# A change to a kernel

A Trainium2 kernel in Tile for eight cores. Each change is traced through the code before it is run; then its result is given, and at the end why.

## The reference

~~~python
import numpy as np
import jax
import jax.numpy as jnp
def _softmax(x, axis=-1):
    return jax.nn.softmax(x, axis=axis)
def _gelu(x):
    return jax.nn.gelu(x, approximate=True)
def _silu(x):
    return jax.nn.silu(x)
def _sigmoid(x):
    return jax.nn.sigmoid(x)
def _layernorm(x, axis=-1, eps=1e-05):
    m = jnp.mean(x, axis=axis, keepdims=True)
    v = jnp.var(x, axis=axis, keepdims=True)
    return (x - m) / jnp.sqrt(v + eps)
def _scatter_add(tgt, idx, src, axis=0):
    return tgt.at[idx].add(src)
def _segment_sum(src, seg, n):
    return jax.ops.segment_sum(src, seg, n)
kernel_name = 'mk_macaron_d1_jaxref_r4_bfeb35'
def setup_float32(seed: int=0):
    np.random.seed(seed)
    _w = jnp.asarray
    def _L0_attn_setup():
        import jax, jax.numpy as jnp
        import numpy as np
        B, S, D = (4, 1024, 256)
        H = 16
        HD = D // H
        def feature_map(x):
            return jnp.exp(-jnp.square(x) * 0.5)
        key = jax.random.key(0)
        ks = jax.random.split(key, 9)
        s = 1.0 / np.sqrt(D)
        return {'x': jax.random.normal(ks[0], (B, S, D), dtype=jnp.float32), 'Wq': jax.random.normal(ks[1], (D, D), dtype=jnp.float32) * s, 'bq': jax.random.normal(ks[2], (D,), dtype=jnp.float32) * s, 'Wk': jax.random.normal(ks[3], (D, D), dtype=jnp.float32) * s, 'bk': jax.random.normal(ks[4], (D,), dtype=jnp.float32) * s, 'Wv': jax.random.normal(ks[5], (D, D), dtype=jnp.float32) * s, 'bv': jax.random.normal(ks[6], (D,), dtype=jnp.float32) * s, 'Wo': jax.random.normal(ks[7], (D, D), dtype=jnp.float32) * s, 'bo': jax.random.normal(ks[8], (D,), dtype=jnp.float32) * s}
    _L0_attn_in = _L0_attn_setup()
    def _L0_ffn_setup():
        import jax, jax.numpy as jnp
        import numpy as np
        CAPACITY_FACTOR = 1.25
        key = jax.random.key(0)
        k1, k2, k3, k4 = jax.random.split(key, 4)
        B, T, D, F, E = (4, 1024, 256, 1024, 8)
        s = 0.02
        return {'x': jax.random.normal(k1, (B, T, D), dtype=jnp.float32), 'wg': jax.random.normal(k2, (D, E), dtype=jnp.float32) * s, 'W1': jax.random.normal(k3, (E, D, F), dtype=jnp.float32) * s, 'b1': jnp.zeros((E, F), dtype=jnp.float32), 'W2': jax.random.normal(k4, (E, F, D), dtype=jnp.float32) * s, 'b2': jnp.zeros((E, D), dtype=jnp.float32)}
    _L0_ffn_in = _L0_ffn_setup()
    _d = {'L0_attn_x': _L0_attn_in['x'], 'L0_attn_Wq': _L0_attn_in['Wq'], 'L0_attn_bq': _L0_attn_in['bq'], 'L0_attn_Wk': _L0_attn_in['Wk'], 'L0_attn_bk': _L0_attn_in['bk'], 'L0_attn_Wv': _L0_attn_in['Wv'], 'L0_attn_bv': _L0_attn_in['bv'], 'L0_attn_Wo': _L0_attn_in['Wo'], 'L0_attn_bo': _L0_attn_in['bo'], 'L0_ffn_wg': _L0_ffn_in['wg'], 'L0_ffn_W1': _L0_ffn_in['W1'], 'L0_ffn_b1': _L0_ffn_in['b1'], 'L0_ffn_W2': _L0_ffn_in['W2'], 'L0_ffn_b2': _L0_ffn_in['b2']}
    _x0 = _d['L0_attn_x']
    _d['L0_attn_x'] = jax.random.normal(jax.random.fold_in(jax.random.key(0), 1), (8, 512, 256), dtype=_x0.dtype)
    del _x0
    return _d
def reference_float32(L0_attn_x, L0_attn_Wq, L0_attn_bq, L0_attn_Wk, L0_attn_bk, L0_attn_Wv, L0_attn_bv, L0_attn_Wo, L0_attn_bo, L0_ffn_wg, L0_ffn_W1, L0_ffn_b1, L0_ffn_W2, L0_ffn_b2):
    def _L0_attn_ref(x, Wq, bq, Wk, bk, Wv, bv, Wo, bo):
        import jax, jax.numpy as jnp
        import numpy as np
        B, S, D = (4, 1024, 256)
        H = 16
        HD = D // H
        def feature_map(x):
            return jnp.exp(-jnp.square(x) * 0.5)
        b, s, _ = x.shape
        q = feature_map((x @ Wq + bq).reshape(b, s, H, HD))
        k = feature_map((x @ Wk + bk).reshape(b, s, H, HD))
        v = (x @ Wv + bv).reshape(b, s, H, HD)
        coeff = jnp.sum(q * k, axis=-1, keepdims=True)
        qkv = coeff * v
        out = qkv.reshape(b, s, H * HD)
        return out @ Wo + bo
    def _L0_ffn_ref(x, wg, W1, b1, W2, b2):
        import jax, jax.numpy as jnp
        import numpy as np
        CAPACITY_FACTOR = 1.25
        B, T, D = x.shape
        E = wg.shape[1]
        N = B * T
        capacity = int(N / E * CAPACITY_FACTOR) + 1
        xf = x.reshape(N, D)
        logits = xf @ wg
        scores = jax.nn.softmax(logits, axis=-1)
        top1 = jnp.argmax(scores, axis=-1)
        combine_w = jnp.take_along_axis(scores, top1[:, None], axis=1)[:, 0]
        oh = jax.nn.one_hot(top1, E, dtype=jnp.int32)
        rank = jnp.take_along_axis(jnp.cumsum(oh, axis=0), top1[:, None], axis=1)[:, 0] - 1
        valid = rank < capacity
        trash = E * capacity
        slot = jnp.where(valid, top1 * capacity + rank, trash)
        buf = jnp.zeros((E * capacity + 1, D), dtype=x.dtype).at[slot].set(xf)
        eb = buf[:E * capacity].reshape(E, capacity, D)
        h = jax.nn.gelu(jnp.einsum('ecd,edf->ecf', eb, W1) + b1[:, None, :], approximate=False)
        y = jnp.einsum('ecf,efd->ecd', h, W2) + b2[:, None, :]
        yf = y.reshape(E * capacity, D)
        gathered = yf[jnp.minimum(slot, E * capacity - 1)]
        out_flat = jnp.where(valid[:, None], gathered, 0.0) * combine_w[:, None]
        return out_flat.reshape(B, T, D)
    x = L0_attn_x
    x = x + 0.5 * _L0_ffn_ref(_layernorm(x, axis=-1), L0_ffn_wg, L0_ffn_W1, L0_ffn_b1, L0_ffn_W2, L0_ffn_b2)
    x = x + _L0_attn_ref(_layernorm(x, axis=-1), L0_attn_Wq, L0_attn_bq, L0_attn_Wk, L0_attn_bk, L0_attn_Wv, L0_attn_bv, L0_attn_Wo, L0_attn_bo)
    x = x + 0.5 * _L0_ffn_ref(_layernorm(x, axis=-1), L0_ffn_wg, L0_ffn_W1, L0_ffn_b1, L0_ffn_W2, L0_ffn_b2)
    return x
_drawn_inputs = setup_float32
def setup_float32(seed=0):
    import zlib
    import numpy as np
    out = dict(_drawn_inputs(seed))
    spreads = {'L0_ffn_b1': (0.0, 0.8), 'L0_ffn_b2': (0.0, 0.776)}
    factors = {'L0_attn_bq': 5.461,
     'L0_attn_bk': 5.699,
     'L0_attn_bo': 7.665,
     'L0_ffn_wg': 3.876,
     'L0_ffn_W1': 5.173,
     'L0_ffn_W2': 4.786}
    for name, (base, spread) in spreads.items():
        noise = np.random.default_rng([zlib.crc32(name.encode()), seed]).standard_normal(out[name].shape)
        drawn = base * np.exp(spread * noise) if base else spread * noise
        out[name] = jnp.asarray(drawn.astype(out[name].dtype))
    for name, factor in factors.items():
        out[name] = (out[name] * factor).astype(out[name].dtype)
    return out
def setup_inputs():
    return {k: jnp.asarray(v).astype(jnp.bfloat16) for k, v in setup_float32(0).items()}
def reference(**inputs):
    out = reference_float32(**{k: v.astype(jnp.float32) for k, v in inputs.items()})
    return jax.tree.map(lambda v: v.astype(jnp.bfloat16), out)
~~~

## The kernel

This version passes the check below. Parts that the changes do not touch are left out, as marked.

~~~python
from concourse import bass, mybir
from concourse.replica_groups import get_dma_mask_from_physical, logical_to_physical_core_id
from concourse.libnrt import PhysicalAddress
F32 = mybir.dt.float32
BF = mybir.dt.bfloat16
FP = mybir.dt.float16
I32 = mybir.dt.int32
ACT = mybir.ActivationFunctionType
ALU = mybir.AluOpType
AX = mybir.AxisListType
ENG = mybir.EngineType
E, D, F, T, NT, CAP = 8, 256, 1024, 512, 4, 641
W = 512
NB = 3
WF = 160
# ... lines 16 to 19 left out
    return {"L0_attn_x": (("core_a", "core_b", "hbm"), None, None)}
def kernel(tc, ins, outs):
    nc = tc.nc
    x = ins["L0_attn_x"]
    out = outs[0]
    PE, SC, V, G = nc.tensor, nc.scalar, nc.vector, nc.gpsimd
    with (
# ... lines 27 to 48 stand in the diff
        V.memset(ones2[:], 1.0)
        ones = ones2[:, 0:128]
        brow = cp.tile([128, 4, D], BF, name="brow")
        V.memset(brow[:].rearrange("p a b -> p (a b)").bitcast(F32), 0.0)
        w1_sb = [cp.tile([128, 2, F], BF, name=f"w1_{e}") for e in range(E)]
        w2_sb = [cp.tile([128, 8, D], BF, name=f"w2_{e}") for e in range(E)]
        wa = {n: cp.tile([128, 2, D], BF, name="wa_" + n) for n in "qkvo"}
# ... lines 56 to 79 left out
        G.affine_select(out=idf[:], in_=ones, pattern=[[-1, 128]], compare_op=ALU.is_equal,
                        fill=0.0, base=0, channel_multiplier=1)
        desc = cp.tile([128, 1, E], F32, name="desc")
        G.iota(desc[:, 0, :], pattern=[[-1, E]], base=E, channel_multiplier=0, allow_small_or_imprecise_dtypes=True)
        tri = cp.tile([128, 128], FP, name="tri")
        G.affine_select(out=tri[:], in_=ones, pattern=[[1, 128]], compare_op=ALU.is_gt,
                        fill=0.0, base=0, channel_multiplier=-1)
# ... lines 87 to 94 left out
        iota = cp.tile([128, E, W], FP, name="iota")
        G.iota(iota[:, :, 0:WF], pattern=[[W, E], [1, WF]], base=-2048, channel_multiplier=0,
               allow_small_or_imprecise_dtypes=True)
        tri8 = cp.tile([128, 8, 8], F32, name="tri8")
        G.affine_select(out=tri8[:], in_=ones2[:, 0:64].rearrange("p (a b) -> p a b", b=8),
                        pattern=[[1, 8], [-1, 8]], compare_op=ALU.is_gt, fill=0.0, base=0, channel_multiplier=0)
        ysta = wk.tile([128, E, 2, W], BF, name="ysta")
        G.memset(ysta[:].bitcast(F32), 0.0)
        idb = cp.tile([128, 128], BF, name="idb")
        V.tensor_copy(out=idb[:], in_=idf[:])
        yc = wk.tile([128, 2, 2 * W], BF, name="yc")
        pid = G.partition_id()
        sreg = {"pe": [PE.shape_register(i) for i in range(32)],
                "act": [SC.shape_register(i) for i in range(32)],
                "dve": [V.shape_register(i) for i in range(32)]}
        def bc(ap, shape):
            return ap.to_broadcast(shape)
# ... lines 112 to 114 left out
        SH = [128, NT, E]
# ... lines 116 to 118 left out
        def route(lg, rstd, L):
            R = {}
            mx = wk.tile([128, NT, 1], F32, name=f"mx{L}")
# ... lines 122 to 127 left out
            oh = wk.tile(SH, FP, name=f"oh{L}")
            V.tensor_tensor(out=oh[:], in0=bc(desc[:], SH), in1=bc(m2[:], SH), op=ALU.is_equal)
            step = wk.tile(SH, FP, name=f"step{L}")
            V.tensor_tensor(out=step[:], in0=bc(desc[:], SH), in1=bc(m2[:], SH), op=ALU.is_lt)
            pr = bank([128, 1 + NT, E], F32, f"pr{L}")
            if L == 2:
                keep_warm(5, bank([128, D], F32, "warm2")[:])
            pst_ = bank([128, 1, E], F32, f"pstep{L}")
            for t in range(NT):
                PE.matmul(pr[:, 0, :], lhsT=ones, rhs=oh[:, t, :], start=(t == 0), stop=(t == NT - 1),
                          skip_group_check=True)
            for t in range(NT):
# ... lines 140 to 149 stand in the diff
            V.tensor_reduce(out=ob[:], in_=obase[:], axis=AX.X, op=ALU.add)
            lc = wk.tile(SH, F32, name=f"lc{L}")
            V.tensor_tensor(out=lc[:], in0=lg, in1=bc(mx[:], SH), op=ALU.subtract)
            cnt = wk.tile([1, E], I32, name=f"cnt{L}")
            V.tensor_scalar(out=cnt[:], in0=pr[0:1, 0, :], scalar1=1.0, scalar2=None, op0=ALU.max)
            ohs = wk.tile(SH, F32, name=f"ohs{L}")
            V.tensor_tensor(out=ohs[:], in0=pr[:, 1 : 1 + NT, :], in1=oh[:], op=ALU.mult)
            xw = wk.tile([1, 1], I32, name=f"xw{L}")
            V.tensor_reduce(out=xw[:], in_=pr[0:1, 0, :], axis=AX.X, op=ALU.max)
            rk = wk.tile([128, NT], F32, name=f"rk{L}")
            V.tensor_reduce(out=rk[:], in_=ohs[:], axis=AX.X, op=ALU.add)
            slot = wk.tile([128, NT], F32, name=f"slot{L}")
            sti = wk.tile([1, E], I32, name=f"sti{L}")
            ts = wk.tile([128, 2, E], F32, name=f"ts{L}")
            V.tensor_tensor(out=lc[:], in0=lc[:], in1=bc(rstd[:].unsqueeze(2), SH), op=ALU.mult)
            V.tensor_tensor(out=slot[:], in0=rk[:], in1=ob[:], op=ALU.add)
            V.tensor_copy(out=ts[:, 0, :], in_=pr[:, 0, :])
            V.tensor_copy(out=sti[:], in_=pst_[0:1, 0, :])
# ... lines 168 to 185 stand in the diff
            SC.preload_act_table(ACT.Gelu)
        def ptiles(L):
            return [(wk.tile([128, 5, W], BF, name=f"Pa{L}_{t}", tag=f"Pa{t}"),
                     wk.tile([128, 3, W], BF, name=f"Pb{L}_{t}", tag=f"Pb{t}")) for t in range(NT)]
        def pslice(P, t, es):
            return P[t][0][:, es, :] if es.stop <= 5 else P[t][1][:, es.start - 5 : es.stop - 5, :]
        def onehot(R, P, scale, es, ts=range(NT), eng=V):
            for t in ts:
# ... lines 194 to 204 stand in the diff
                           allow_small_or_imprecise_dtypes=True)
                    for t in range(NT):
                        kw = dict(scalar2=scale[:, t : t + 1], op1=ALU.mult) if scale is not None else dict(scalar2=None)
                        for es in (slice(0, 5), slice(5, 8)):
                            G.tensor_scalar(out=pslice(P, t, es)[:, :, lo:hi], in0=iota[:, es, lo:hi],
                                            scalar1=R["slot"][:, t : t + 1], op0=ALU.is_equal, **kw)
# ... lines 211 to 218 stand in the diff
                inc = cc.remote_dma_broadcast_einops(allc[:], ts[:, 0, :], remote_sem=recv,
                                                     repeat="R p f -> S p R f")
                cc.wait_inc(recv, inc, acquire=[allc[:]])
            R["allc"] = allc
        def capacity(R, L):
            mc = wk.tile([128, 8, E], F32, name=f"mc{L}")
# ... lines 225 to 230 stand in the diff
                G.tensor_tensor(out=sc2[:, :, 0:n], in0=sc2[:, :, 0:n], in1=sc2[:, :, n : 2 * n], op=ALU.add)
            gr = wk.tile([128, NT], F32, name=f"gr{L}")
            G.tensor_tensor(out=gr[:], in0=sc2[:, :, 0], in1=R["rk"][:], op=ALU.add)
            G.tensor_scalar(out=gr[:], in0=gr[:], scalar1=float(CAP), scalar2=0.5, op0=ALU.is_lt, op1=ALU.mult)
            cw = wk.tile([128, NT, 1], FP if L == 1 else F32, name=f"cw{L}")
# ... lines 236 to 262 stand in the diff
                eng.tensor_scalar(out=R["PT"][:, c, :], in0=R["cb"][:], scalar1=pcol[:, c : c + 1], scalar2=None,
                                  op0=ALU.is_equal)
        def cw_rows(R, L):
            R["cwb"] = row_of(R["cw"], f"cwb{L}")
        def weigh(R, cs):
            for c in cs:
                V.tensor_tensor(out=R["PT"][:, c, :], in0=R["PT"][:, c, :], in1=R["cwb"][:], op=ALU.mult)
        def experts(R, P, scale, xl, L, hooks):
            spe, sdv = sreg["pe"], sreg["dve"]
            sac, sac4 = sreg["act"][0:8], sreg["act"][8:16]
            xg, h, psx, psy = {}, {}, {}, {}
            hook = lambda *key: hooks.get(key, lambda: None)()
# ... lines 275 to 281 left out
            def gather_ev(j):
                e = ORDER[j]
                xg[e] = hp.tile([128, 2, W], BF, name=f"xg{L}_{e}", tag="xg", bufs=3)
# ... lines 285 to 287 left out
            def up(j, pr_):
                e = ORDER[j]
                if e not in h:
                    h[e] = hp.tile([128, 8, W], BF, name=f"h{L}_{e}", tag="h")
                    h[e, 1] = hp.tile([128, NB, W], FP, name=f"hb{L}_{e}", tag="hb")
                for f in (2 * pr_, 2 * pr_ + 1):
                    ps = fbank(f"psh{L}_{e}_{f}")
                    for k in range(2):
                        PE.matmul(ps[:].shape_from_register(spe[e]), lhsT=w1_sb[e][:, k, f * 128 : (f + 1) * 128],
                                  rhs=xg[e][:, k, :].shape_from_register(spe[e]), start=(k == 0), stop=(k == 1))
                    if f < NB:
                        V.tensor_scalar(out=h[e, 1][:, f, :].shape_from_register(sdv[e]),
                                        in0=ps[:].shape_from_register(sdv[e]), scalar1=b1c(e, f), scalar2=None,
                                        op0=ALU.add)
                    else:
                        SC.activation(out=h[e][:, f, :].shape_from_register(sac[e]),
                                      in_=ps[:].shape_from_register(sac[e]), func=ACT.Gelu, bias=b1c(e, f))
            def up_last(j):
                e = ORDER[j]
                SC.activation(out=h[e][:, 0:NB, :].shape_from_register(sac4[e]),
                              in_=h[e, 1][:].shape_from_register(sac4[e]), func=ACT.Gelu)
            def down(j, f):
                e = ORDER[j]
                if f == FO[0]:
                    psy[e] = [fbank(f"psy{L}_{e}_{k}") for k in range(2)]
                for k in range(2):
                    PE.matmul(psy[e][k][:].shape_from_register(spe[e]), lhsT=w2_sb[e][:, f, k::2],
                              rhs=h[e][:, f, :].shape_from_register(spe[e]), start=(f == FO[0]), stop=(f == FO[-1]))
            def down_ev(j):
                e = ORDER[j]
                last = j == E - 1
                for k in range(2):
                    dst = yc[:, k, 0:W] if last else ysta[:, e, k, :]
                    if last and k == 1:
                        SC.activation(out=dst.shape_from_register(sac[e]), in_=psy[e][k][:].shape_from_register(sac[e]),
                                      func=ACT.Identity, bias=b2c(e, k))
                    else:
                        V.tensor_scalar(out=dst.shape_from_register(sdv[e]), in0=psy[e][k][:].shape_from_register(sdv[e]),
                                        scalar1=b2c(e, k), scalar2=None, op0=ALU.add)
                if not last:
                    G.tensor_copy(out=yc[:, :, bass.ds(R["start"][e], WF)], in_=ysta[:, e, :, 0:WF])
                if j == E - 2:
                    with tc.If(R["nmax"] > WF):
                        for u in ORDER[:-1]:
                            G.tensor_copy(out=yc[:, :, bass.ds(R["start"][u], W)], in_=ysta[:, u, :, :])
# ... lines 333 to 339 stand in the diff
                keep_warm(5, bank([128, D], F32, "warm4")[:])
            onehot(R, P, scale, slice(2, 5), (0, 1))
            gather_ev(0)
            gather_ev(1)
            onehot(R, P, scale, slice(2, 5), (2,))
            up(0, PO[0])
            up(0, PO[1])
# ... lines 347 to 355 left out
            for e in range(E):
# ... lines 357 to 360 left out
                    down(e, FO[2 * i + 1])
                if e + 1 < E:
                    up_last(e + 1)
                if e + 3 < E:
                    gather_mm(e + 3)
                hook(e, "d")
                down_ev(e)
# ... lines 368 to 373 stand in the diff
            for t in range(NT):
                PE.transpose(out=pst[k][:, t * 128 : (t + 1) * 128], in_=x_sb[:, t, k::2], identity=idb[:])
        V.tensor_copy(out=xT[:, 0, :], in_=pst[0][:])
        SC.copy(out=xT[:, 1, :], in_=pst[1][:])
        psl = bank([128, 2 * NT, E], F32, "psl1")
        for k in range(2):
            PE.matmul(psl[:, NT, :], lhsT=ones, rhs=wg_sb[:, k, :], start=(k == 0), stop=(k == 1),
                      skip_group_check=True)
# ... lines 382 to 396 left out
        V.tensor_copy(out=wgs[:, 0, :], in_=psl[:, NT, :])
        lg1 = wk.tile(SH, F32, name="lg1")
        V.tensor_tensor(out=lg1[:], in0=bc(mv1[:, :, 0:1], SH), in1=bc(wgs[:], SH), op=ALU.mult)
        V.tensor_tensor(out=lg1[:], in0=psl[:, 0:NT, :], in1=lg1[:], op=ALU.subtract)
        wgc = cp.tile([128, 2, E], FP, name="wgc")
        rstd1 = wk.tile([128, NT], F32, name="rstd1")
        rsqrt(rstd1[:], mv1[:, :, 1], 1.0)
        nb1 = wk.tile([128, NT], F32, name="nb1")
        V.scalar_tensor_tensor(out=nb1[:], in0=mv1[:, :, 0], scalar=-1.0, in1=rstd1[:], op0=ALU.mult, op1=ALU.mult)
        xn1 = wk.tile([128, NT, D], FP, name="xn1", tag="xn")
        for t in range(NT):
# ... lines 408 to 419 stand in the diff
        V.tensor_copy(out=cols[:], in_=psb[:])
        b1c = lambda e, f: cols[:, 8 * e + f : 8 * e + f + 1]
        b2c = lambda e, k: cols[:, 64 + 8 * k + e : 65 + 8 * k + e]
# ... lines 423 to 428 stand in the diff
        bd1 = cp.tile([128, 8, 16], FP, name="bd1")
        bdo = cp.tile([128, 8, 16], FP, name="bdo")
        G.affine_select(out=bd1[:], in_=ones.rearrange("p (a b) -> p a b", b=16), pattern=[[-16, 8], [0, 16]],
                        compare_op=ALU.is_ge, fill=0.0, base=0, channel_multiplier=1)
        G.affine_select(out=bdo[:], in_=bd1[:], pattern=[[16, 8], [0, 16]],
                        compare_op=ALU.is_ge, fill=0.0, base=15, channel_multiplier=-1)
        HT = T // 2
        hs = [slice(0, HT), slice(HT, T)]
        accc = []
        def residual1():
            for i in range(2):
                a = bank([128, 2, HT], F32, f"accc{i}")
                for k2 in range(2):
                    for k in range(2):
                        PE.matmul(a[:, k2, :], lhsT=cmat[:, k, k2:D:2], rhs=xT[:, k, hs[i]],
                                  start=(k == 0 and k2 == 0), stop=False, skip_group_check=True)
                accc.append(a)
# ... lines 446 to 455 stand in the diff
                PE.matmul(psc[:], lhsT=yc[:, k, c * 128 : (c + 1) * 128], rhs=cmat[:, k, :], start=(k == 0),
                          stop=(k == 1), skip_group_check=True)
            eng = V.tensor_copy if c % 2 == 0 else SC.copy
            eng(out=ysc[:, c, :], in_=psc[:])
        sq = [hp.tile([128, 2, HT], BF, name=f"sqx{i}", tag="sq") for i in range(2)]
        rb = [hp.tile([128, 1, HT], F32, name=f"rb{i}", tag="rb") for i in range(2)]
        xn2 = [hp.tile([128, 2, HT], FP, name=f"xn2{i}", tag="xn2") for i in range(2)]
        s4 = [hp.tile([128, 4, HT], FP, name=f"s4{i}", tag="s4") for i in range(2)]
# ... lines 464 to 505 left out
        def a_bo(i):
            for k in range(2):
                PE.matmul(accc[i][:, k, :], lhsT=brow[:, 3, k::2], rhs=ones2[:], start=False, stop=False,
                          skip_group_check=True)
        def a_wo(i):
            for k in range(2):
                for m in range(2):
                    PE.matmul(accc[i][:, k, :], lhsT=wa["o"][:, m, k::2], rhs=qv[i][:, m, :], start=False,
                              stop=(m == 1), skip_group_check=True)
            (V.tensor_copy if i == 0 else SC.copy)(out=x3b[:, :, hs[i]], in_=accc[i][:])
# ... lines 516 to 522 stand in the diff
            for t in (2 * i, 2 * i + 1):
                for k in range(2):
                    PE.matmul(psl2[0][:, t, :], lhsT=x3b[:, k, t * 128 : (t + 1) * 128], rhs=wgc[:, k, :],
                              start=(k == 0), stop=(k == 1), skip_group_check=True)
            for t in (2 * i, 2 * i + 1):
                pcs[t] = bank([128, D + 2], F32, f"pcs{t}")
                for k in range(2):
                    PE.matmul(pcs[t][:], lhsT=x3b[:, k, t * 128 : (t + 1) * 128], rhs=cmat[:, k, :],
                              start=(k == 0), stop=(k == 1), skip_group_check=True)
        def ln3_sq(i):
            for t in (2 * i, 2 * i + 1):
                SC.activation(out=junk[:, t, :], in_=pcs[t][:, 0:D], func=ACT.Square, accum_out=ssq[:, t : t + 1])
        def ln3_ev(i):
            for t in (2 * i, 2 * i + 1):
                SC.copy(out=x3c[:, t, :], in_=pcs[t][:])
        a_accc(0)
        a_sq(0)
        a_accc(1, [0])
        a_var(0)
        a_accc(1, [1])
# ... lines 543 to 565 left out
        mean2 = wk.tile([128, NT, 1], F32, name="mean2")
        V.tensor_tensor(out=mean2[:, :, 0], in0=pmean[:], in1=mv1[:, :, 0], op=ALU.add)
# ... lines 568 to 571 left out
        ln3_sq(0)
        x3c = wk.tile([128, NT, D + 2], BF, name="x3c")
        ln3(1)
        rstd3 = wk.tile([128, NT], F32, name="rstd3")
        ln3_sq(1)
        rsqrt(rstd3[:], ssq[:], 1.0 / D)
        R2 = route(psl2[0][:], rstd3, 2)
# ... lines 579 to 600 stand in the diff
                PE.transpose(out=pt[:, k, :], in_=yc[:, k, c * 128 : (c + 1) * 128], identity=idb[:])
            eng = V.tensor_copy if c % 2 == 0 else SC.copy
            eng(out=ys[:, c, :].rearrange("p (a k) -> p k a", k=2), in_=pt[:])
        fin = [wk.tile([128, D], BF, name=f"fin{t}") for t in range(NT)]
        every = [wk.tile([128, E, D], BF, name=f"every{t}", tag=f"Pa{t}") for t in range(NT)]
        po = [bank([128, D], F32, f"po{t}") for t in range(NT)]
        for t in range(NT):
            for c in range(NT):
                PE.matmul(po[t][:], lhsT=R2["PT"][:, c, t * 128 : (t + 1) * 128], rhs=ys[:, c, :], start=(c == 0),
# ... lines 610 to 615 stand in the diff
                first = arm.logical - r
                phys = [logical_to_physical_core_id(first + i, arm.node_id_4) for i in range(8)]
                dst = PhysicalAddress.from_phys(phys[0])
                masks = [get_dma_mask_from_physical(p, phys[0]) for p in phys]
                for t in range(NT if r else 0):
                    cc.remote_dma(every[t][:, r, 0:D], fin[t][:], remote_sem=cc.sems[t], pid=dst.pnc,
                                  routing_id=dst.rid, dma_engine_mask=masks[r])
                if r == 0:
                    cc.wait_entry_barrier(synchronizes=[v[:, :, 0:D] for v in every])
                    for t in range(NT):
                        cc.wait_inc(cc.sems[t], sum(bin(m).count("1") for m in masks[1:]), acquire=[every[t][:, :, 0:D]])
# ... lines 627 to 632 left out
~~~

## The check

Each version is built for the chip and then run in the instruction-level simulator with its race detector on. The run must end, and the outputs must be finite and agree with the reference within bounds. A version can fail by a data race, a semaphore race, a deadlock, NaN or inf, wrong values, a read of memory that it has not written, or a refusal by the build. The simulator fills memory that was never written with NaN and refuses most reads of bytes that still belong to an earlier tile. Tile gives a tile its slot at its first write; tiles of one tag take their slots in the order in which the code first writes them, while other ready work may be reordered; a deadlock over slots is found when the kernel is built.

## Change 1, to the kernel above

~~~diff
--- before.py
+++ after.py
@@ -27,22 +27,31 @@
         tc.sbuf_pool(name="const", bufs=1) as cp,
         tc.sbuf_pool(name="wk", bufs=1) as wk,
         tc.sbuf_pool(name="hp", bufs=2) as hp,
-        tc.psum_pool(name="ps", bufs=1) as pp,
         tc.manual_schedule(engines={ENG.PE, ENG.Activation, ENG.DVE, ENG.Pool}),
     ):
+        psum = {}
+        def open_psum(name):
+            psum["cm"] = tc.psum_pool(name=name, bufs=1)
+            psum["pool"] = psum["cm"].__enter__()
+        def close_psum():
+            psum["cm"].__exit__(None, None, None)
         def bank(shape, dt, name):
-            return pp.tile(shape, dt, name=name, tag="b", bufs=8)
+            return psum["pool"].tile(shape, dt, name=name, tag="b", bufs=8)
+        def pair(name, tag):
+            return psum["pool"].tile([128, 2, W], F32, name=name, tag=tag, bufs=3 if tag == "h" else 1)
         def fbank(name):
             return bank([128, W], F32, name)
+        open_psum("ps1")
         pidv = nc.sync.partition_id()
-        x_sb = wk.tile([128, NT, D], BF, name="x_sb")
+        x_sb = wk.tile([128, NT, D], BF, name="x_sb", tag="x_sb")
         xin = x[0].rearrange("(t p) d -> p t d", p=128)
         nc.sync.dma_start(out=x_sb[:, 0:2, :], in_=xin[:, 0:2, :])
         SC.dma_start(out=x_sb[:, 2:4, :], in_=xin[:, 2:4, :])
         wg_sb = cp.tile([128, 2, E], BF, name="wg_sb")
         SC.dma_start(out=wg_sb[:], in_=ins["L0_ffn_wg"].rearrange("(p k) e -> p k e", k=2))
-        rows = cp.tile([64, 128], BF, name="rows")
-        SC.dma_start(out=rows[:], in_=ins["L0_ffn_b1"].rearrange("e (f p) -> (e f) p", p=128))
+        rows = cp.tile([128, 128], BF, name="rows")
+        V.memset(rows[:].bitcast(F32), 0.0)
+        SC.dma_start(out=rows[0:64, :], in_=ins["L0_ffn_b1"].rearrange("e (f p) -> (e f) p", p=128))
         rows2 = cp.tile([8, D], BF, name="rows2")
         SC.dma_start(out=rows2[:], in_=ins["L0_ffn_b2"][:, :])
         ones2 = cp.tile([128, D], FP, name="ones2")
@@ -140,10 +149,27 @@
                 o = pr[:, 1 + t, :]
                 for u in range(t):
                     PE.matmul(o, lhsT=ones, rhs=oh[:, u, :], start=(u == 0), stop=False, skip_group_check=True)
-                PE.matmul(o, lhsT=tri[:], rhs=oh[:, t, :], start=(t == 0), stop=True, skip_group_check=True)
+                PE.matmul(o, lhsT=tri[:], rhs=oh[:, t, :], start=(t == 0), stop=(L == 1), skip_group_check=True)
             for t in range(NT):
                 PE.matmul(pst_[:, 0, :], lhsT=ones, rhs=step[:, t, :], start=(t == 0), stop=(t == NT - 1),
                           skip_group_check=True)
+            if L == 2:
+                for u in range(NT):
+                    PE.matmul(pr[:, 1 : 1 + NT, :], lhsT=ones, rhs=bc(step[:, u : u + 1, :], SH), start=False,
+                              stop=(u == NT - 1), skip_group_check=True)
+                lc = wk.tile(SH, F32, name=f"lc{L}")
+                V.tensor_tensor(out=lc[:], in0=lg, in1=bc(mx[:], SH), op=ALU.subtract)
+                V.tensor_tensor(out=lc[:], in0=lc[:], in1=bc(rstd[:].unsqueeze(2), SH), op=ALU.mult)
+                cnt = wk.tile([1, E], I32, name=f"cnt{L}")
+                V.tensor_scalar(out=cnt[:], in0=pr[0:1, 0, :], scalar1=1.0, scalar2=None, op0=ALU.max)
+                ohs = wk.tile(SH, F32, name=f"ohs{L}")
+                V.tensor_tensor(out=ohs[:], in0=pr[:, 1 : 1 + NT, :], in1=oh[:], op=ALU.mult)
+                xw = wk.tile([1, 1], I32, name=f"xw{L}")
+                V.tensor_reduce(out=xw[:], in_=pr[0:1, 0, :], axis=AX.X, op=ALU.max)
+                slot = wk.tile([128, NT], F32, name=f"slot{L}")
+                V.tensor_reduce(out=slot[:], in_=ohs[:], axis=AX.X, op=ALU.add)
+                R.update(oh=oh, slot=slot, rk=slot, lc=lc, cnt=cnt, xw=xw, pr=pr, pst=pst_)
+                return R
             obase = wk.tile(SH, F32, name=f"obase{L}")
             V.tensor_tensor(out=obase[:], in0=oh[:], in1=bc(base_f[:], SH), op=ALU.mult)
             ob = wk.tile([128, NT], F32, name=f"ob{L}")
@@ -168,18 +194,28 @@
             V.tensor_copy(out=ts[:, 1, :], in_=pst_[:, 0, :])
             R.update(oh=oh, slot=slot, rk=rk, lg=lg, mx=mx, lc=lc, cnt=cnt, xw=xw, sti=sti, ts=ts)
             return R
+        def starts2(R):
+            ts = wk.tile([128, 2, E], F32, name="ts2")
+            V.tensor_copy(out=ts[:, 0, :], in_=R["pr"][:, 0, :])
+            V.tensor_copy(out=ts[:, 1, :], in_=R["pst"][:, 0, :])
+            sti = wk.tile([1, 2, E], I32, name="sti2")
+            V.tensor_copy(out=sti[:, 0, :], in_=ts[0:1, 1, :])
+            V.tensor_scalar(out=sti[:, 1, :], in0=ts[0:1, 1, :], scalar1=ts[0:1, 0, E - 1 : E], scalar2=None, op0=ALU.add)
+            R.update(ts=ts, sti=sti)
         def load_counts(R, eng):
             _, vals = nc.values_load_multi_w_load_instructions(
                 R["cnt"][:], engines=[eng], min_val=1, max_val=T,
                 skip_runtime_bounds_check_because="a count of 512 one-hot rows, raised to at least 1")
             return vals
-        def shapes(R, eng, nm):
+        def shapes(R, eng, nm, L):
             vals = load_counts(R, {"pe": ENG.PE, "act": ENG.Activation, "dve": ENG.DVE}[nm])
             for h in range(2):
                 g = range(4 * h, 4 * h + 4)
                 eng.move_shape([sreg[nm][i] for i in g], [[(1, vals[i])] for i in g])
                 if nm == "act":
-                    eng.move_shape([sreg[nm][8 + i] for i in g], [[(1, vals[i]), (W, NB)] for i in g])
+                    eng.move_shape([sreg[nm][8 + i] for i in g], [[(1, vals[i]), (W, NB if L == 1 else 2)] for i in g])
+                if nm == "pe" and L == 2:
+                    eng.move_shape([sreg[nm][8 + i] for i in g], [[(0, vals[i])] for i in g])
         def softmax_terms(R, L):
             R["ex"] = wk.tile(SH, F32, name=f"ex{L}")
             SC.activation(out=R["ex"][:], in_=R["lc"][:], func=ACT.Exp)
@@ -194,11 +230,14 @@
                 kw = dict(scalar2=scale[:, t : t + 1], op1=ALU.mult) if scale is not None else dict(scalar2=None)
                 eng.tensor_scalar(out=pslice(P, t, es)[:, :, 0:WF], in0=iota[:, es, 0:WF],
                                 scalar1=R["slot"][:, t : t + 1], op0=ALU.is_equal, **kw)
-        def onehot_rest(R, P, scale):
+        def largest(R):
             _, (nmax,) = nc.values_load_multi_w_load_instructions(
                 R["xw"][:], engines=[ENG.Pool], min_val=0, max_val=T,
                 skip_runtime_bounds_check_because="the largest count of 512 one-hot rows")
             R["nmax"] = nmax
+        def onehot_rest(R, P, scale):
+            largest(R)
+            nmax = R["nmax"]
             for lo, hi in ((WF, WG), (WG, W)):
                 with tc.If(nmax > lo):
                     G.iota(iota[:, :, lo:hi], pattern=[[W, E], [1, hi - lo]], base=lo - 2048, channel_multiplier=0,
@@ -211,8 +250,12 @@
         def counts(R, L):
             oh, ts = R["oh"], R["ts"]
             _, R["start"] = nc.values_load_multi_w_load_instructions(
-                R["sti"][:], engines=[ENG.Pool], min_val=0, max_val=T,
+                R["sti"][:] if L == 1 else R["sti"][:, 0, :], engines=[ENG.Pool], min_val=0, max_val=T,
                 skip_runtime_bounds_check_because="a prefix sum of one-hot counts over 512 rows")
+            if L == 2:
+                _, R["out"] = nc.values_load_multi_w_load_instructions(
+                    R["sti"][:, 1, 0 : E - 1], engines=[ENG.Pool], min_val=0, max_val=T,
+                    skip_runtime_bounds_check_because="a sum of one-hot counts over 512 rows")
             allc = wk.tile([128, 8, E], F32, name=f"allc{L}")
             with tc.collective(replica_groups=GROUP, shared_outs=[allc[:]], sems=1) as cc:
                 (recv,) = cc.sems
@@ -225,6 +268,8 @@
             G.tensor_tensor(out=mc[:], in0=R["allc"][:], in1=bc(mask8[:], [128, 8, E]), op=ALU.mult)
             for n in (4, 2, 1):
                 G.tensor_tensor(out=mc[:, 0:n, :], in0=mc[:, 0:n, :], in1=mc[:, n : 2 * n, :], op=ALU.add)
+            if L == 2:
+                G.tensor_tensor(out=mc[:, 0:1, :], in0=mc[:, 0:1, :], in1=R["ts"][:, 1:2, :], op=ALU.subtract)
             sc2 = wk.tile(SH, F32, name=f"sc2{L}")
             G.tensor_tensor(out=sc2[:], in0=R["oh"][:], in1=bc(mc[:, 0:1, :], SH), op=ALU.mult)
             for n in (4, 2, 1):
@@ -236,27 +281,37 @@
             G.tensor_tensor(out=cw[:, :, 0], in0=R["sm"][:], in1=gr[:], op=ALU.mult)
             R["cw"] = cw
         def softmax_sum(R, L):
+            comp = wk.tile([128, NT, 1], FP, name=f"comp{L}")
+            if L == 2:
+                cs = wk.tile([128, NT], F32, name="cs")
+                V.tensor_scalar(out=cs[:], in0=R["slot"][:], scalar1=R["ts"][:, 0, E - 1 : E], scalar2=None, op0=ALU.add)
+                wrap = wk.tile([128, NT], F32, name="wrap")
+                V.tensor_scalar(out=wrap[:], in0=cs[:], scalar1=float(T), scalar2=-float(T), op0=ALU.is_ge, op1=ALU.mult)
+                V.tensor_tensor(out=comp[:, :, 0], in0=cs[:], in1=wrap[:], op=ALU.add)
+                R["comp"] = comp
+                return
             sc1 = wk.tile(SH, F32, name=f"sc1{L}")
             V.tensor_tensor(out=sc1[:], in0=R["oh"][:], in1=bc(R["ts"][:, 1:2, :], SH), op=ALU.mult)
             cr = wk.tile([128, NT], F32, name=f"cr{L}")
             V.tensor_reduce(out=cr[:], in_=sc1[:], axis=AX.X, op=ALU.add)
-            comp = wk.tile([128, NT, 1], FP, name=f"comp{L}")
             V.tensor_tensor(out=comp[:, :, 0], in0=cr[:], in1=R["rk"][:], op=ALU.add)
             R["comp"] = comp
+            softmax_norm(R, L)
+        def softmax_norm(R, L):
             sm = wk.tile([128, NT], F32, name=f"sm{L}")
             V.tensor_reduce(out=sm[:], in_=R["ex"][:], axis=AX.X, op=ALU.add)
             V.reciprocal(out=sm[:], in_=sm[:])
             R["sm"] = sm
         def row_of(col, name):
-            pc = fbank("p" + name)
+            pc = fbank("p" + name)[:] if name[-1] != "2" else pair("p" + name, "h")[:, 0, :]
             for t in range(NT):
                 PE.matmul(pc[:, t * 128 : (t + 1) * 128], lhsT=col[:, t, :].to_broadcast([128, 128]), rhs=idf[:],
                           start=True, stop=True, skip_group_check=True)
             r = wk.tile([128, T], FP, name=name, tag=name[:-1])
-            SC.copy(out=r[:], in_=pc[:])
+            SC.copy(out=r[:], in_=pc)
             return r
-        def comp_rows(R):
-            R["cb"] = row_of(R["comp"], "compb_")
+        def comp_rows(R, L):
+            R["cb"] = row_of(R["comp"], f"compb{L}")
             R["PT"] = wk.tile([128, NT, T], FP, name="PT", tag="PT")
         def match(R, eng, cs):
             for c in cs:
@@ -333,7 +388,7 @@
             FO = [4, 5, 3, 6, 7, 0, 1, 2]
             PO = [0, 2, 1, 3]
             onehot(R, P, scale, slice(0, 2))
-            shapes(R, V, "dve")
+            shapes(R, V, "dve", L)
             gather_mm(0)
             gather_mm(1)
             if L == 2:
@@ -368,6 +423,123 @@
                 if e + 3 < E:
                     gather_ev(e + 3)
                 hook(e)
+        def experts2(R, xl, hooks):
+            spe, sdv, sac = sreg["pe"], sreg["dve"], sreg["act"]
+            h, psy = {}, {}
+            hook = lambda *key: hooks.get(key, lambda: None)()
+            P = [wk.tile([128, T], BF, name=f"P2_{t}", tag=f"Pa{t}") for t in range(NT)]
+            xg = [wk.tile([128, 2, W], BF, name=f"xg2_{e}", tag=f"Pb{e}") if e < NT else
+                  hp.tile([128, 2, W], BF, name=f"xg2_{e}", tag="xg", bufs=3) if e < E - 1 else
+                  wk.tile([128, 2, W], BF, name=f"xg2_{e}", tag="x_sb") for e in range(E)]
+            def onehot2(sl, ts_):
+                for t in ts_:
+                    V.tensor_scalar(out=P[t][:, sl], in0=iota[:, 4, sl], scalar1=R["slot"][:, t : t + 1],
+                                    scalar2=rstd3[:, t : t + 1], op0=ALU.is_equal, op1=ALU.mult)
+            def gather(sl):
+                for k in range(2):
+                    for t in range(NT):
+                        PE.matmul(psx[:, k, sl], lhsT=xl(t, k), rhs=P[t][:, sl], start=(t == 0), stop=(t == NT - 1),
+                                  skip_group_check=True)
+            def bias(o, e, lhsT, c):
+                PE.matmul(o.shape_from_register(spe[e]), lhsT=lhsT,
+                          rhs=idb[:, c : c + 1].to_broadcast([128, W]).shape_from_register(spe[8 + e]),
+                          start=True, stop=False, skip_group_check=True)
+            def up(e, p):
+                if e not in h:
+                    h[e] = hp.tile([128, 8, W], BF, name=f"h2_{e}", tag="h")
+                    h[e, 1] = hp.tile([128, NB, W], FP, name=f"hb2_{e}", tag="hb")
+                ps = pair(f"psh2_{e}_{p}", "h")
+                for i in range(2):
+                    f = 2 * p + i
+                    if p == 2:
+                        bias(ps[:, i, :], e, rows[:], 8 * e + f)
+                    for k in range(2):
+                        PE.matmul(ps[:, i, :].shape_from_register(spe[e]), lhsT=w1_sb[e][:, k, f * 128 : (f + 1) * 128],
+                                  rhs=xg[e][:, k, :].shape_from_register(spe[e]), start=(k == 0 and p != 2),
+                                  stop=(k == 1), skip_group_check=True)
+                if p == 2:
+                    SC.activation(out=h[e][:, 4:6, :].shape_from_register(sac[8 + e]),
+                                  in_=ps[:].shape_from_register(sac[8 + e]), func=ACT.Gelu)
+                    return
+                for i in range(2):
+                    f = 2 * p + i
+                    if p == 0:
+                        V.tensor_scalar(out=h[e, 1][:, i, :].shape_from_register(sdv[e]),
+                                        in0=ps[:, i, :].shape_from_register(sdv[e]), scalar1=b1c(e, f), scalar2=None,
+                                        op0=ALU.add)
+                    else:
+                        SC.activation(out=h[e][:, f, :].shape_from_register(sac[e]),
+                                      in_=ps[:, i, :].shape_from_register(sac[e]), func=ACT.Gelu, bias=b1c(e, f))
+            def up_last(e):
+                SC.activation(out=h[e][:, 0:2, :].shape_from_register(sac[8 + e]),
+                              in_=h[e, 1][:, 0:2, :].shape_from_register(sac[8 + e]), func=ACT.Gelu)
+            def down(e, fs):
+                if fs[0] == FO[0]:
+                    psy[e] = pair(f"psy2_{e}", "y")
+                for f in fs:
+                    for k in range(2):
+                        PE.matmul(psy[e][:, k, :].shape_from_register(spe[e]), lhsT=w2_sb[e][:, f, k::2],
+                                  rhs=h[e][:, f, :].shape_from_register(spe[e]), start=(f == FO[0]), stop=(f == FO[-1]),
+                                  skip_group_check=True)
+            def down_ev(e):
+                last = e == E - 1
+                for k in range(2):
+                    dst = yc[:, k, 0:W] if last else ysta[:, e, k, :]
+                    if last and k == 1:
+                        SC.activation(out=dst.shape_from_register(sac[e]), in_=psy[e][:, k, :].shape_from_register(sac[e]),
+                                      func=ACT.Identity, bias=b2c(e, k))
+                    else:
+                        V.tensor_scalar(out=dst.shape_from_register(sdv[e]),
+                                        in0=psy[e][:, k, :].shape_from_register(sdv[e]), scalar1=b2c(e, k),
+                                        scalar2=None, op0=ALU.add)
+                if not last:
+                    G.tensor_copy(out=yc[:, :, bass.ds(R["out"][e], WF)], in_=ysta[:, e, :, 0:WF])
+                if e == E - 2:
+                    with tc.If(R["nmax"] > WF):
+                        for u in range(E - 1):
+                            G.tensor_copy(out=yc[:, :, bass.ds(R["out"][u], W)], in_=ysta[:, u, :, :])
+            def split(es):
+                for e in es:
+                    G.tensor_copy(out=xg[e][:, :, 0:WF], in_=xgc[:, :, bass.ds(R["start"][e], WF)])
+            FO = [4, 5, 0, 1, 2, 3, 6, 7]
+            head, rest = slice(0, WF), slice(WF, T)
+            psx = pair("psx2", "h")
+            onehot2(head, range(NT))
+            gather(head)
+            shapes(R, V, "dve", 2)
+            starts2(R)
+            counts(R, 2)
+            onehot2(rest, (0, 1))
+            V.tensor_copy(out=xg[0][:, :, 0:WF], in_=psx[:, :, head])
+            SC.copy(out=xgc[:, :, head], in_=psx[:, :, head])
+            onehot2(rest, (2, 3))
+            gather(rest)
+            SC.copy(out=xgc[:, 0, rest], in_=psx[:, 0, rest])
+            V.tensor_copy(out=xgc[:, 1, rest], in_=psx[:, 1, rest])
+            with tc.If(R["nmax"] > WF):
+                for e in range(E):
+                    G.tensor_copy(out=xg[e][:, :, WF:W], in_=xgc[:, :, bass.ds(R["start"][e] + WF, W - WF)])
+            split([1, 2])
+            G.tensor_tensor(out=mean2[:], in0=mean2[:], in1=x3c[:, :, D : D + 1], op=ALU.add)
+            split([3, 4, 5, 6, 7])
+            for p in (0, 2, 1, 3):
+                up(0, p)
+            up_last(0)
+            hook("first")
+            for e in range(E):
+                nxt = e + 1 < E
+                if nxt:
+                    up(e + 1, 0)
+                    up(e + 1, 2)
+                    up(e + 1, 1)
+                down(e, FO[0:4])
+                hook(e)
+                if nxt:
+                    up_last(e + 1)
+                    up(e + 1, 3)
+                down(e, FO[4:8])
+                down_ev(e)
+            close_psum()
         xT = wk.tile([128, 2, T], BF, name="xT")
         pst = [bank([128, T], BF, f"pst{k}") for k in range(2)]
         for k in range(2):
@@ -408,12 +580,12 @@
             SC.activation(out=xn1[:, t, :], in_=x_sb[:, t, :], func=ACT.Identity, scale=rstd1[:, t : t + 1],
                           bias=nb1[:, t : t + 1])
         R1 = route(lg1[:], rstd1, 1)
-        shapes(R1, PE, "pe")
+        shapes(R1, PE, "pe", 1)
         P1 = ptiles(1)
         softmax_terms(R1, 1)
-        shapes(R1, SC, "act")
+        shapes(R1, SC, "act", 1)
         psb = bank([128, 80], BF, "psb")
-        PE.transpose(out=psb[:, 0:64], in_=rows[:], identity=idb[0:64, 0:64])
+        PE.transpose(out=psb[:, 0:64], in_=rows[0:64, :], identity=idb[0:64, 0:64])
         for k in range(2):
             PE.transpose(out=psb[:, 64 + 8 * k : 72 + 8 * k], in_=rows2[:, k::2], identity=idb[0:8, 0:8])
         cols = cp.tile([128, 80], F32, name="cols")
@@ -423,6 +595,10 @@
         onehot_rest(R1, P1, None)
         mask8 = cp.tile([128, 8, 1], F32, name="mask8")
         G.tensor_copy(out=mask8[:], in_=tri8[:, bass.ds(pid, 1), :].rearrange("p a b -> p b a"))
+        G.iota(iota[:, 4, WF:W], pattern=[[1, W - WF]], base=WF, channel_multiplier=0,
+               allow_small_or_imprecise_dtypes=True)
+        xgc = wk.tile([128, 2, 2 * W], BF, name="xgc")
+        G.memset(xgc[:].bitcast(F32), 0.0)
         pcol = cp.tile([128, NT], F32, name="pcol")
         G.iota(pcol[:], pattern=[[128, NT]], base=0, channel_multiplier=1, allow_small_or_imprecise_dtypes=True)
         counts(R1, 1)
@@ -446,10 +622,10 @@
         experts(R1, P1, None, lambda t, k: xn1[:, t, k::2], 1,
                 {("first",): lambda: (softmax_sum(R1, 1), capacity(R1, 1),
                                       V.tensor_copy(out=wgc[:], in_=psl[:, NT + 1 : NT + 3, :])),
-                 (1,): lambda: (comp_rows(R1), match(R1, V, range(NT))), (4,): lambda: cw_rows(R1, 1),
+                 (1,): lambda: (comp_rows(R1, 1), match(R1, V, range(NT))), (4,): lambda: cw_rows(R1, 1),
                  (5,): lambda: weigh(R1, [0, 1]), (6,): lambda: (weigh(R1, [2, 3]), residual1())})
         SC.preload_act_table_set("natural_log_exp_and_others")
-        ysc = wk.tile([128, NT, D + 2], BF, name="ysc")
+        ysc = wk.tile([128, NT, D + 2], BF, name="ysc", tag="ysc")
         for c in range(NT):
             psc = bank([128, D + 2], F32, f"psc{c}")
             for k in range(2):
@@ -516,7 +692,7 @@
         psl2 = {}
         pcs = {}
         ssq = wk.tile([128, NT], F32, name="ssq")
-        junk = wk.tile([128, NT, D], BF, name="junk")
+        junk = hp.tile([128, NT, D], BF, name="junk", tag="s4")
         def ln3(i):
             if i == 0:
                 psl2[0] = bank([128, NT, E], F32, "psl2")
@@ -579,22 +755,22 @@
         ln3_ev(0)
         ln3_ev(1)
         softmax_terms(R2, 2)
+        largest(R2)
         keep_warm(8, bank([128, D], F32, "warm3")[:])
-        shapes(R2, PE, "pe")
-        shapes(R2, SC, "act")
-        P2 = ptiles(2)
-        onehot_rest(R2, P2, rstd3)
-        counts(R2, 2)
-        G.tensor_tensor(out=mean2[:], in0=mean2[:], in1=x3c[:, :, D : D + 1], op=ALU.add)
-        onehot(R2, P2, rstd3, slice(5, 8), (0, 1, 2), eng=G)
+        shapes(R2, PE, "pe", 2)
+        shapes(R2, SC, "act", 2)
         x3m = wk.tile([128, NT, D], FP, name="x3m", tag="xn")
         def uncentre(t):
             G.tensor_scalar(out=x3m[:, t, :], in0=x3c[:, t, 0:D], scalar1=mean2[:, t, :], scalar2=None, op0=ALU.add)
-        experts(R2, P2, rstd3, lambda t, k: x3c[:, t, k:D:2], 2,
-                {(0,): lambda: (softmax_sum(R2, 2), capacity(R2, 2)), (1,): lambda: (comp_rows(R2), uncentre(0)),
-                 (2,): lambda: (match(R2, V, [0]), uncentre(1)), (3,): lambda: (match(R2, V, [1]), uncentre(2)),
-                 (4,): lambda: (match(R2, V, [2]), uncentre(3)), (5,): lambda: match(R2, V, [3])})
-        ys = wk.tile([128, NT, D], BF, name="ys")
+        close_psum()
+        open_psum("ps2")
+        experts2(R2, lambda t, k: x3c[:, t, k:D:2],
+                 {("first",): lambda: (softmax_sum(R2, 2), softmax_norm(R2, 2)),
+                  (0,): lambda: capacity(R2, 2), (1,): lambda: (comp_rows(R2, 2), uncentre(0)),
+                  (2,): lambda: (match(R2, V, [0]), uncentre(1)), (3,): lambda: (match(R2, V, [1]), uncentre(2)),
+                  (4,): lambda: (match(R2, V, [2]), uncentre(3)), (5,): lambda: match(R2, V, [3])})
+        open_psum("ps3")
+        ys = wk.tile([128, NT, D], BF, name="ys", tag="ysc")
         for c in range(NT):
             pt = bank([128, 2, 128], BF, f"pt{c}")
             for k in range(2):
@@ -610,6 +786,7 @@
                           stop=(c == NT - 1), skip_group_check=True)
             V.scalar_tensor_tensor(out=fin[t][:], in0=po[t][:], scalar=R2["cw"][:, t, :], in1=x3m[:, t, :],
                                    op0=ALU.mult, op1=ALU.add)
+        close_psum()
         with tc.collective(replica_groups=GROUP, shared_outs=[v[:, :, 0:D] for v in every], sems=NT) as cc:
             for arm in tc.SwitchCoreId([ENG.Pool], n=128):
                 r = arm.logical % 8
~~~

### Trace

1. Hunks in order.
   - Pools: the single PSUM pool becomes `open_psum`/`close_psum`. `pair` adds tags "h" (3 x 2 banks) and "y" (1 x 2 banks). `x_sb` gets a tag, and `rows` grows to 128 partitions with a memset.
   - `route`: for L=2 the step counts are accumulated into `pr[:, 1:5, :]`, `slot` is taken from there, and the function returns early.
   - `starts2`: builds `ts2` and `sti2` from `R["pr"]` and `R["pst"]`.
   - `shapes`: takes L and adds `spe[8..15]` with step 0.
   - `largest` is split off, `counts` loads `R["out"]`, and `capacity` subtracts starts.
   - `softmax_sum` computes `comp` with a wrap, and `row_of` uses `pair` for a name ending in 2.
   - `experts2`: compact gather into `psx`, `xgc` and `xg[e]`, then paired up and down banks.
   - Prelude: `iota[:, 4, WF:W]` is rewritten, and `xgc` is zeroed.
   - `junk` moves to tag "s4", and `ysc` and `ys` share a slot.
   - The driver closes ps1, opens ps2 then ps3, and closes at the end.

2. Bank totals. ps1 has 8 slots of tag "b". ps2 has 3 x 2 + 1 x 2 = 8 banks, since `[128, 2, W]` F32 is 4 KiB per partition, two banks. ps3 has 8 again. The sum equals PSUM's eight banks. `ps[:, i, :]` is exactly one bank, so each `start` in `up` or `down` clears bits only in its own bank.

3. `rows` and the bias matmul. `V.memset(rows[:].bitcast(F32), 0.0)` precedes the 64-row DMA, so partitions 64 to 127 are zero. `bias(ps[:, i, :], e, rows[:], 8 * e + f)` multiplies by column c of the identity, broadcast along the free dimension, and yields row c of `rows` on every column. For e=7, f=5, c is 61, below 64. Bias and weight matmuls are both start-then-accumulate in one bank, with `start=(k == 0 and p != 2)`. The arithmetic holds.

4. What does slot mean for L=2? `desc` holds 8-e. `step` is `desc < m2`, so it is 1 where e lies above the chosen expert. Summed over all tokens this is the number of tokens with a smaller expert, the start of e. The intended value in `pr[:, 1+t, e]` is exclusive rank plus start. `ohs` selects the chosen e, and the reduction gives the compact position. `capacity` takes the starts away again with `mc - ts[:, 1:2, :]`. The intent is consistent.

5. Do the written bits allow that accumulation? `pr` is `[128, 5, 8]` F32, 160 bytes, in one bank and on all four quadrants. The Trainium skill's PSUM page says that a first matmul (`start`) clears the bits of the whole 2 KiB bank on the quadrants written. It also says that a matmul without it overwrites where the bit is clear. By hand on PE, in queue order:
   - `pr[:, 0, :]`: t=0 starts, and bits are set on columns 0-7.
   - t=0: `matmul(o, lhsT=tri, start=True)` clears the bank and sets columns 8-15.
   - t=1: u=0 has `start=(u == 0)`, clears the bank and sets 16-23. The tri matmul adds there.
   - t=2: u=0 clears, sets 24-31; u=1 and tri add.
   - t=3: u=0 clears, sets 32-39; u=1, u=2 and tri add.

   After the loop only columns 32-39 have their bit set. Data of columns 0-31 stays, with bits clear.

6. Next come the added matmuls: `PE.matmul(pr[:, 1 : 1 + NT, :], lhsT=ones, rhs=bc(step[:, u : u + 1, :], SH), start=False, ...)`. They write columns 8-39. For u=0, columns 8-31 (t=0, 1, 2) have clear bits, so they are overwritten and the exclusive ranks are lost. Columns 32-39 add. For u=1, 2, 3 all bits are set and all add. Final content: t=0, 1, 2 hold only start(e), and t=3 holds start(e) plus rank. `pst_` matmuls in between write another tile's bank, and do not restore these bits. `stop=(L == 1)` does not help, since stop has no effect on the bits.

7. Does any line restore the ranks? `V.tensor_reduce(out=slot[:], in_=ohs[:], ...)` reads these values directly, and nothing adds rank later. Every token of t=0, 1, 2 that chose expert e therefore has the same slot, start(e). In `onehot2` 384 tokens fall on at most eight columns, `gather` sums their normalised rows, and most compact columns are zero or come from t=3 alone. `comp` repeats the wrong slot, so `match` returns the same row to all of them. The expert output is of the size of the residual (the FFN factors near 5), so the error is large. Everything stays finite: empty columns are zero, and counts come from `pr[:, 0, :]`, whose data is intact. `residual1` in the same file starts its bank only once, with `start=(k == 0 and k2 == 0)`, because it accumulates later. The new code lacks that form.

8. `starts2` reads `R["pr"]` and `R["pst"]` after `close_psum()` and `open_psum("ps2")`, and after `gather(head)` wrote `psx2`. Could the bytes belong to another tile by then? If the release follows all accessors, the write of `psx` waits for these V reads. Nothing before them on V needs `psx`, so that ordering has no cycle. If the release sits at the pool's exit, this is a read of a released tile. The printed lines do not settle it. It stays a possible earlier refusal.

9. Compact offsets. `sti[:, 1, :]` is start plus count of expert 7, at most 512. `yc` is 1024 wide, so 512 + 512 fits. Expert 7 writes `yc[:, k, 0:cnt]`, and its `comp`, slot + count - 512, becomes its rank. Overrun columns of an earlier e are rewritten by the next e in Pool order. `xgc` is zeroed to 1024, and the largest read ends at 512 + 160 + 352 = 1024. These fit.

10. Remaining operands. `iota[:, 4, 0:WF]` has values 512*4 - 2048 + i = i, and `WF:W` is rewritten with base WF after `onehot_rest(R1, ...)`. GpSimd reads only SBUF in `split`. `junk` at 4 x 256 x 2 bytes equals an `s4` slot. `xg2_7` in slot "x_sb" has 2 KiB, as `x_sb` has. `compb2` shares the "compb" tag with `compb1`, whose readers are in the first expert pass.

11. Weighing. The lost ranks of step 6 are met on every schedule, because PE writes PSUM in issue order and each `start` clears the bank. The closed-pool read is only possible. The forecast is a run that ends finite with a wrong second FFN.

Verdict before the run: it gives wrong values (chance of passing: 9 in 100).

### Result

The version gave wrong values.

~~~text
AssertionError: relative error 1.282840e+00 > 2e-2
assert 1.2828400805285853 < 0.02
~~~

## Trying a fix

Steps 5 and 6 of the trace found this fault. The relative error 1.282840e+00 against 2e-2 fits ranks overwritten by the `start=False` matmuls over `pr[:, 1 : 1 + NT, :]`. This repair keeps the written bits: `pr[:, 0, :]` starts the bank once, the rank groups never.

~~~diff
--- before.py
+++ after.py
@@ -149,6 +149,6 @@
                 o = pr[:, 1 + t, :]
                 for u in range(t):
-                    PE.matmul(o, lhsT=ones, rhs=oh[:, u, :], start=(u == 0), stop=False, skip_group_check=True)
-                PE.matmul(o, lhsT=tri[:], rhs=oh[:, t, :], start=(t == 0), stop=(L == 1), skip_group_check=True)
+                    PE.matmul(o, lhsT=ones, rhs=oh[:, u, :], start=False, stop=False, skip_group_check=True)
+                PE.matmul(o, lhsT=tri[:], rhs=oh[:, t, :], start=False, stop=(L == 1), skip_group_check=True)
             for t in range(NT):
                 PE.matmul(pst_[:, 0, :], lhsT=ones, rhs=step[:, t, :], start=(t == 0), stop=(t == NT - 1),
~~~

The `t == 0` matmul into `pr[:, 0, :]` clears the bits of the bank, so the first write to each rank column overwrites and every later one adds, the starts included. PE keeps this order, and no space total changes. Both passes of `route` share the form. The wrong values could have hidden a second slip in `experts2`, but its offsets, wrap and bias rows agree when recounted. Chance of passing: 88 in 100.

The patched version passed the check.

The run confirms that the patch cures the fault: the ranks and starts now add in PSUM. It was not run on a chip. Nothing is given up, but no run tested the first pass's `start=False` alone. A place remains: with no token for expert 7, `cnt` is still 1, so `down_ev(7)` overwrites column 0 of `yc`, which then holds the first row of the lowest expert that has a token; the pass does not show that case safe.

## Why change 1 failed

The deciding rule is the one on the Trainium skill's PSUM page: a first matmul clears the written-bits of its whole 2 KiB bank on the quadrants it writes, but leaves the data. Before the change that was harmless, since each group in `pr` was complete before the next `start` and no later matmul added to it. A chip would give wrong numbers as well: the page describes trn2 silicon raising no error here.

The trace in hindsight. The forecast was right, by the right cause. Steps 5 to 7 decided it, and they hold. Step 8's open doubt, `starts2` reading `pr` and `pst_` after `close_psum()`, is answered for this check: the failing version reached the comparison without a refusal, and the patched version keeps that order and passed. Step 9 leaves out that `cnt` is raised to at least 1, which matters where expert 7 has no token.

To carry over. When a change adds an accumulating matmul over columns that several earlier groups opened in one PSUM bank, list which columns have been written since the last `start` there, on the same quadrants. In every other column the first matmul without `start` overwrites the data, and only later ones add.
